# A change to a kernel

A Trainium2 kernel in raw Bass. Each change is traced through the code before it is run; then its result is given, and at the end why.

## The inputs

From the reference program:

~~~python
kernel_name = 'mk_early_fusion_d1_tok_img1024_r4_550f61'
~~~

The reference program's inputs, by name, type and shape:

~~~text
x: float32 [16, 3, 256, 256]
txt: float32 [16, 128, 256]
L0_tok_scharr: float32 [2, 1, 3, 3]
L0_attn_qkv_w: float32 [768, 256]
L0_attn_qkv_b: float32 [768]
L0_attn_proj_w: float32 [256, 256]
L0_attn_proj_b: float32 [256]
L0_ffn_gate_w: float32 [8, 256]
L0_ffn_gate_b: float32 [8]
L0_ffn_w1: float32 [8, 256, 352]
L0_ffn_b1: float32 [8, 352]
L0_ffn_w3: float32 [8, 256, 352]
L0_ffn_b3: float32 [8, 352]
L0_ffn_w2: float32 [8, 352, 256]
L0_ffn_b2: float32 [8, 256]
L0_ffn_sw1: float32 [256, 352]
L0_ffn_sb1: float32 [352]
L0_ffn_sw3: float32 [256, 352]
L0_ffn_sb3: float32 [352]
L0_ffn_sw2: float32 [352, 256]
L0_ffn_sb2: float32 [256]
~~~

## The kernel

This version passes the check below. Parts that the changes do not touch are left out, as marked.

~~~python
from contextlib import ExitStack
import concourse.bass as bass
from concourse import mybir
F32 = mybir.dt.float32
F16 = mybir.dt.float16
U32 = mybir.dt.uint32
I32 = mybir.dt.int32
ALU = mybir.AluOpType
ACT = mybir.ActivationFunctionType
AX = mybir.AxisListType.X
P = 128
IMG = 256
C = 256
KC = C // P
# ... lines 15 to 20 left out
HID = 352
HC = 3
HLAST = HID - 2 * P
TW = 2 * P
TILES_PER = 4
# ... lines 26 to 30 left out
BLK = 8
# ... lines 32 to 36 left out
def need(eng, sem, value):
    if not (isinstance(value, int) and value <= 0):
        eng.wait_ge(sem, value)
def program(nc, x, txt, scharr, qkv_w, qkv_b, proj_w, proj_b, gate_w, gate_b, w1, b1, w3, b3, w2, b2,
# ... lines 41 to 43 left out
    E = w1.shape[0]
    EA = E + 1
# ... lines 46 to 48 left out
    NT = tile_count(B * N, E)
    NW = KC * HID
    xs_d = nc.dram_tensor("xs_scratch", (E * REGION, C), F32, kind="Internal").ap()
    ys_d = nc.dram_tensor("ys_scratch", (NT * TW, C), F32, kind="Internal").ap()
# ... lines 53 to 55 left out
    with ExitStack() as ctx:
# ... lines 57 to 59 left out
        before = sb("before", [P, E, E])
# ... lines 61 to 64 left out
        bias1 = sb("bias1", [P, HC, EA])
        bias3 = sb("bias3", [P, HC, EA])
# ... lines 67 to 75 left out
        tile_no = sb("tile_no", [1, NT])
# ... lines 77 to 82 left out
        tile_red = sb("tile_red", [1, 4, NT])
        tile_tab = sb("tile_tab", [1, 2, NT], I32)
        w1_h = sb("w1_h", [P, EA, KC, HID], F16)
        w1_l = sb("w1_l", [P, EA, KC, HID], F16)
        w3_h = sb("w3_h", [P, EA, KC, HID], F16)
        w3_l = sb("w3_l", [P, EA, KC, HID], F16)
        w2_h = sb("w2_h", [P, EA, HC, C], F16)
        w2_l = sb("w2_l", [P, EA, HC, C], F16)
        with ExitStack() as pa:
            def sa(name, shape, dt=F32):
                return pa.enter_context(nc.sbuf_tensor(name, shape, dt))
            stage = sa("stage", [P, 2 * NW + HC * C])
            nat = stage[:, 0:8 * C].rearrange("p (j c) -> p j c", c=C)
# ... lines 96 to 149 left out
            rows_b1 = flat[0:EA, 8 * P:11 * P].rearrange("p (c n) -> p c n", c=HC)
            rows_b3 = flat[0:EA, 11 * P:14 * P].rearrange("p (c n) -> p c n", c=HC)
# ... lines 152 to 155 left out
            h1 = sa("h1", [P, T, C])
            xn2 = sa("xn2", [P, 2, T, C])
            x2 = sa("x2", [P, 2, KC, N], F16)
            lgs = sa("lgs", [P, T, E])
            rmax = sa("rmax", [P, T])
            rex = sa("rex", [P, T, E])
            rsum = sa("rsum", [P, T])
            rinv = sa("rinv", [P, T])
            score = sa("score", [P, T, E])
            biased = sa("biased", [P, T, E])
            cmp1 = sa("cmp1", [P, T, E, E])
            cmp2 = sa("cmp2", [P, T, E, E])
            rank = sa("rank", [P, T, E])
            pick = sa("pick", [P, T, 2, E])
            pickw = sa("pickw", [P, T, 2, E])
            chosen = sa("chosen", [P, T, E], F16)
            chosen_n = sa("chosen_n", [P, E])
            slot = sa("slot", [P, T, E])
            slot_f = sa("slot_f", [P, T, 2])
            idx = sa("idx", [P, T, 2], U32)
        with ExitStack() as pe_:
            def se(name, shape, dt=F32):
                return pe_.enter_context(nc.sbuf_tensor(name, shape, dt))
            x2c = se("x2c", [P, 2, 2, KC, N], F16)
            h1c = se("h1c", [P, 2, T, C])
            u3 = se("u3", [P, 2, N])
            yg = se("yg", [P, 2, T, 2, C])
            acc = se("acc", [P, 2, T, C])
            hT_h = se("hT_h", [P, 2, HC, N], F16)
            hT_l = se("hT_l", [P, 2, HC, N], F16)
            tile_cmp = se("tile_cmp", [1, NT, E])
            tile_mul = se("tile_mul", [1, NT, E])
            moved = se("moved", [P, E, B * T, 2])
            b2b = se("b2b", [P, E, C])
            xg = se("xg", [P, 2, 2, C])
            xe_h = se("xe_h", [P, 2, KC, TW], F16)
            xe_l = se("xe_l", [P, 2, KC, TW], F16)
            yo = se("yo", [P, 2, 2, C])
# ... lines 194 to 199 stand in the diff
            "bias_done", "filt_done", "chain", "w_in", "w_hi", "w_lo",
            "x_in", "txt_in", "gsum", "gsum0", "gray", "gray_hi", "gray_lo", "gray_z", "gray_st", "strip", "conv", "edge", "hp", "var1", "rst1", "xn1", "xT", "xTh", "xTl",
            "qk", "q_bias", "q_rows", "vps", "vaug", "q_hi", "k_hi", "q_lo", "k_lo", "smax", "mx", "mxT", "av_half", "aug", "st", "exp", "av",
            "vz", "nwt1", "nwt2", "nws1", "nws2", "nmr1", "nmr2", "lnv1", "lnv2", "lnd", "rd", "aof", "aoh", "aol", "pj", "h1", "var2", "rst2", "xn2", "xT2", "x2h", "x2l",
            "lg", "lgs", "rexp", "chosen", "pos", "rt", "pp", "idx", "h1s", "h1_out", "x2_out", "scat",
            "stat1", "stat2",
            "total", "padidx", "padsc", "tab", "tabc",
# ... lines 207 to 213 stand in the diff
        LATE = B - EARLY
        def mm3(out_ap, lh, ll, rh, rl, start, stop):
            nc.tensor.matmul(out_ap, lh, rh, start=start, stop=False)
            nc.tensor.matmul(out_ap, lh, rl, start=False, stop=False)
            return nc.tensor.matmul(out_ap, ll, rh, start=False, stop=stop)
        def row(v):
            return v.rearrange("(a n) -> a n", a=1)
        def rows_of(c):
            return P if c < HC - 1 else HLAST
        def bank_tiles(k):
# ... lines 224 to 229 stand in the diff
        def images(eng, body):
            for i in range(B):
                body(i, i % 2, i >= 1, i >= 2, i >= 3, i == B - 1)
        def after_next(i):
            return not (isinstance(i, int) and i + 2 >= B)
        def groups(eng, count, body, per=2, value=None):
            def group(j, end, size=per):
                seen = {}
                def read(at):
                    if at not in seen:
                        seen[at] = value(j + at)
                    return seen[at]
                for k in range(size):
                    body(j + k, k % 2, end and k == size - 1, *([lambda d, k=k: read(k + d)] if value else []))
            whole = (count - 1) // per
            group(0, False)
            with eng.Fori(1, whole) as u:
                group(per * u, False)
            group(per * whole, True, count - per * whole)
        def in_slot(n, par):
            return 8 * n + 8 * (2 - par)
        @block.sync
        def _(sp):
            def load_x(n):
                need(sp, s["gray_lo"], n)
                for f in range(2):
                    sp.dma_start(xin[:, f], x_r[n, f]).then_inc(s["x_in"], 16)
            def load_txt(n):
                need(sp, s["hp"], n)
                need(sp, s["xn1"], n)
                sp.dma_start(h[:, 2, :], txt[n]).then_inc(s["txt_in"], 16)
            def gray_out(n):
                sp.wait_ge(s["gray_lo"], n + 1)
                for a in range(2):
                    sp.dma_start(gray_d[a, 1:IMG + 1, :].rearrange("(f p) w -> p f w", p=P), gray_hl[:, a]).then_inc(s["gray_st"], 16)
            def strips(n):
                sp.wait_ge(s["gray_st"], 64 + 32 * n + 32)
                need(sp, s["conv"], 2 * n)
                for a in range(2):
                    for dx in range(3):
                        line = gray_d[a, 0:DXR, dx:dx + IMG]
                        src = bass.AP(tensor=line.tensor, offset=line.offset, ap=[line.ap[0], [32 * (IMG + 2), BLK], [1, IMG]])
                        sp.dma_start(strip[DXR * dx:DXR * (dx + 1), a], src).then_inc(s["strip"], 16)
            load_x(0)
            sp.wait_ge(s["q_rows"], 1)
            for part in (0, 32):
                sp.dma_start(bias_f[part:part + 1, :], row(qkv_b[0:C])).then_inc(s["consts_f"], 16)
            sp.dma_start(filt[:, :, :].rearrange("p j n -> p (j n)"), scharr.rearrange("a b c d -> b (a c d)").to_broadcast([P, 18])).then_inc(s["consts_f"], 16)
            for dst, src in ((sel, k_sel), (own_dx, k_own_dx)):
                sp.dma_start(dst[:], src).then_inc(s["consts_f"], 16)
            sp.wait_ge(s["gray_z"], 1)
            for a in range(2):
                sp.dma_start(gray_d[a, 0:1, :], gray_hl[0:1, a, 0, :]).then_inc(s["gray_st"], 16)
                sp.dma_start(gray_d[a, IMG + 1:IMG + 4, :], gray_hl[0:3, a, 0, :]).then_inc(s["gray_st"], 16)
            sp.dma_start(nat[:, 0:6, :], qkv_w.rearrange("(j p) c -> p j c", p=P)).then_inc(s["nat_in"], 16)
            sp.dma_start(ident[:], k_ident).then_inc(s["nat_in"], 16)
            sp.dma_start(nat[:, 6:8, :], proj_w.rearrange("(j p) c -> p j c", p=P)).then_inc(s["nat_in"], 16)
            sp.dma_start(gate_n[:, :], gate_w).then_inc(s["nat_in"], 16)
            sp.dma_start(rows_qb[:, :], qkv_b.rearrange("(j p) -> j p", p=P)).then_inc(s["nat_in"], 16)
            sp.wait_ge(s["pads"], 2)
            for dst, be, bs in ((rows_b1, b1, sb1), (rows_b3, b3, sb3)):
                f = dst[:, :, :].rearrange("e c p -> e (c p)")
                sp.dma_start(f[0:E, 0:HID], be).then_inc(s["rb_in"], 16)
                sp.dma_start(f[E:EA, 0:HID], row(bs)).then_inc(s["rb_in"], 16)
            gray_out(0)
            strips(0)
            load_txt(0)
            for dst, src in ((parity, k_parity), (mask_a, k_mask_a), (mask_t, k_mask_t)):
                sp.dma_start(dst[:], src).then_inc(s["consts"], 16)
            load_x(1)
            for dst, src in ((aug_k, k_aug_k), (mx, k_turn_c)):
                sp.dma_start(dst[:], src).then_inc(s["consts"], 16)
            for dst, src in ((bv, row(qkv_b[2 * C:3 * C])), (pb, row(proj_b)), (sb2b, row(sb2)), (gb, row(gate_b))):
                sp.dma_start(dst[:, :], src.to_broadcast([P, src.shape[1]])).then_inc(s["consts2"], 16)
            for dst, src in ((before, k_before), (tri, k_tri), (ebase, k_ebase), (tile_no, k_tile)):
                sp.dma_start(dst[:], src).then_inc(s["consts2"], 16)
            sp.wait_ge(s["strip"], 96)
            gray_out(1)
            load_x(2)
# ... lines 309 to 322 stand in the diff
            def store_x2(n):
                need(sp, s["x2l"], n + 1)
                sp.dma_start(x2_d[n], x2[:, :, :, :]).then_inc(s["x2_out"], 16)
            sp.wait_ge(s["setup_t"], 1)
            stage_in(E, 0)
            stage_in(0, 1)
            def body(i, par, back1, back2, back3, last):
                if i + 2 < B:
                    gray_out(i + 2)
                if i + 3 < B:
                    load_x(i + 3)
                if i + 2 < B:
                    strips(i + 2)
                if back2:
                    store_x2(i - 2)
                if i + 2 < B:
# ... lines 339 to 348 stand in the diff
            images(sp, body)
            sp.wait_ge(s["conv"], 2 * B)
            sp.wait_ge(s["h1_out"], 16 * EARLY)
            for n in range(EARLY):
                sp.dma_start(h1c[:, n], h1_d[n]).then_inc(s["eh"], 16)
            store_x2(B - 2)
            store_x2(B - 1)
            def rows(dram, r):
                return dram[bass.ds(r, TW), :].rearrange("(t p) d -> p t d", p=P)
            sp.wait_ge(s["total"], 1)
            sp.wait_ge(s["padidx"], 1)
            for e in range(E):
                behind = sp.value_load(pad_row[0:1, e:e + 1], min_val=0, max_val=E * REGION - TW)
                sp.dma_start(rows(xs_d, behind), zrow[:, :].rearrange("p (a c) -> p a c", a=1).to_broadcast([P, 2, C])).then_inc(s["padsc"], 16)
            sp.wait_ge(s["scat"], 96 * B)
            sp.wait_ge(s["padsc"], 16 * E)
            sp.wait_ge(s["tab"], 1)
            def load_tile(j, par, used):
                need(sp, s["xT3"], used)
                first = sp.value_load(tile_tab[0:1, 1, bass.ds(j, 1)], min_val=0, max_val=E * REGION - TW)
                sp.dma_start(xg[:, par], rows(xs_d, first)).then_inc(s[f"xg{par}"], 16)
            load_tile(0, 0, 0)
            load_tile(1, 1, 0)
# ... lines 372 to 380 stand in the diff
                sp.dma_start(x2c[:, par], x2_d[image_of(n)]).then_inc(s[f"cx{par}"], 16)
            def load_h1(n, par):
                need(sp, s["cacc"], 3 * n - 3)
                sp.dma_start(h1c[:, par], h1_d[image_of(n)]).then_inc(s[f"ch{par}"], 16)
            def image_of(m):
                return m + EARLY if not isinstance(m, int) or m < LATE else m - LATE
            sp.wait_ge(s["x2_out"], 16 * B)
            sp.wait_ge(s["h1_out"], 16 * B)
            sp.wait_ge(s["est"], 16 * EARLY)
            sp.wait_ge(s["eup"], 6 * EARLY)
            for m in range(2):
                load_x2(m, m)
                load_h1(m, m)
            def send(m, par):
                sp.wait_ge(s["cdone"], m + 1)
                sp.dma_start(out_r[image_of(m)], acc[:, par]).then_inc(s[f"co{par}"], 16)
            def body_c(m, par, last):
                if not isinstance(m, int) or m + 2 < LATE:
                    load_x2(m + 2, par)
                load_h1(m + 2, par)
                send(m, par)
            groups(sp, LATE, body_c)
            for m in range(LATE, B):
                send(m, m % 2)
            sp.wait_ge(s["co0"], 16 * (B // 2))
            sp.wait_ge(s["co1"], 16 * (B // 2))
        @block.tensor
        def _(pe):
            pe.wait_ge(s["nat_in"], 80)
            pe.wait_ge(s["rb_in"], 64)
            def turn(slot, in_, n):
                return nc.tensor.transpose(ps[:, slot // 4, P * (slot % 4):P * (slot % 4) + n], in_, ident[0:n, 0:n])
            for j in range(8):
                for k in range(KC):
                    turn(j * KC + k, nat[:, j, k * P:(k + 1) * P], P)
            for k in range(KC):
                turn(16 + k, gate_n[:, k * P:(k + 1) * P], E)
            turn(18, rows_qb[:, :], 6)
            for c in range(HC):
                turn(20 + c, rows_b1[:, c, :], EA)
                last = turn(24 + c, rows_b3[:, c, :], EA)
# ... lines 422 to 436 left out
            def turn_rows(src, sem, free=None):
                for k in range(KC):
                    if k == 1 and free is not None:
                        pe.wait_ge(s["h1"], free)
                    for t in range(T):
                        last = nc.tensor.transpose(ps[:, FB + k, t * P:(t + 1) * P], src[:, t, k * P:(k + 1) * P], ident[:, :])
# ... lines 443 to 634 left out
                smax(i, 3)
                attention(i, 2)
                masks_and_turn(i, 3)
                if not back1:
                    lows(1, 0)
                    conv(2, 0)
                elif not last:
                    pe.wait_ge(s["q_lo"], 4 * i + 6)
                if i + 2 < B:
                    conv(i + 2, 1)
                scores(i, 3)
                if i + 2 < B:
                    pe.wait_ge(s["edge"], 2 * i + 6)
                if not last:
                    pe.wait_ge(s["k_lo"], 2 * i + 3)
                else:
                    pe.wait_ge(s["h1"], 2 * i)
                if back1:
                    front_x2(i - 1)
            def early_up(k):
                c = k % HC
                m = rows_of(c)
                if c == 0:
                    pe.wait_ge(s["ex"], 16 * EARLY)
                need(pe, s["eprod"], k - 1)
                for j, (wh, wl) in enumerate(((w3_h, w3_l), (w1_h, w1_l))):
                    for kc in range(KC):
                        last = mm3(ps[0:m, 2 * (k % 2) + j, 0:N], wh[:, E, kc, c * P:c * P + m], wl[:, E, kc, c * P:c * P + m],
                                   x2c[:, k // HC, 0, kc, :], x2c[:, k // HC, 1, kc, :], kc == 0, kc == KC - 1)
                    last.then_inc(s["eup"], 1)
            def early_down(n, t):
                d = T * n + t
                if t == 0:
                    pe.wait_ge(s["ehl"], HC * n + HC)
                need(pe, s["eacc"], d - 1)
                for c in range(HC):
                    m = rows_of(c)
                    r = slice(t * P, (t + 1) * P)
                    last = mm3(ps[:, 4 + d % 2, 0:C], hT_h[0:m, n, c, r], hT_l[0:m, n, c, r], w2_h[0:m, E, c, :], w2_l[0:m, E, c, :], c == 0, c == HC - 1)
# ... lines 674 to 680 stand in the diff
            pe.wait_ge(s["pp"], B - 2)
            gate(B - 2)
            pe.wait_ge(s["lgs"], B - 1)
            project(B - 1, range(T))
            early_up(1)
            early_up(2)
            pe.wait_ge(s["h1"], 2 * B)
            position(B - 2)
            early_up(3)
            pe.wait_ge(s["pp"], B - 1)
            front_x2(B - 1)
            early_up(4)
            pe.wait_ge(s["x2l"], B)
            gate(B - 1)
            early_up(5)
            pe.wait_ge(s["lgs"], B)
            position(B - 1)
            pe.wait_ge(s["pp"], B)
            nc.tensor.matmul(ps[:, FB + 1, TOT:TOT + E], tri[:, 1, :], counts[:, :], start=True, stop=True).then_inc(s["total"], 1)
            for n in range(EARLY):
                for t in range(T):
                    early_down(n, t)
            pe.wait_ge(s["tab"], 1)
            pe.wait_ge(s["eprod"], HC * EARLY)
            pe.wait_ge(s["eacc"], T * EARLY)
            def turn_tile(n, par, nth):
                pe.wait_ge(s[f"xg{par}"], nth)
                need(pe, s["xel"], n - 1)
                for t in range(2):
                    for k in range(KC):
                        last = nc.tensor.transpose(ps[:, 6 + par, k * TW + t * P:k * TW + (t + 1) * P], xg[:, par, t, k * P:(k + 1) * P], ident[:, :])
                last.then_inc(s["xT3"], 1)
            def up(n, par, c, e, xh, xl, width, names):
                m = rows_of(c)
                need(pe, s[names["prod"]], 3 * n + c - 1)
                o = (par + c) % 2
                for j, (wh, wl) in enumerate(((w3_h, w3_l), (w1_h, w1_l))):
                    for k in range(KC):
                        wv = [a[:, e, k, c * P:c * P + m] if isinstance(e, int) else
                              a[:, bass.ds(e, 1), k, c * P:c * P + m].rearrange("p a n -> p (a n)") for a in (wh, wl)]
                        last = mm3(ps[0:m, 2 * o + j, 0:width], wv[0], wv[1], xh[:, k, :], xl[:, k, :], k == 0, k == KC - 1)
                    last.then_inc(s[names["up"]], 1)
            def down(n, par, t, e, names):
                for c in range(HC):
                    m = rows_of(c)
                    r = slice(t * P, (t + 1) * P)
                    wv = [a[0:m, e, c, :] if isinstance(e, int) else
                          a[0:m, bass.ds(e, 1), c, :].rearrange("p a n -> p (a n)") for a in (w2_h, w2_l)]
                    last = mm3(ps[:, 4 + t, 0:C], hT_h[0:m, par, c, r], hT_l[0:m, par, c, r], wv[0], wv[1], c == 0, c == HC - 1)
                last.then_inc(s[names["yps"]], 1)
            def expert(j):
                return pe.value_load(tile_tab[0:1, 0, bass.ds(j, 1)], min_val=0, max_val=E - 1)
            NB = dict(prod="prod", up="up", yps="yps")
            turn_tile(0, 0, 16)
# ... lines 735 to 745 stand in the diff
                    turn_tile(j + 2, par, in_slot(j + 2, par))
                e = expert_of(0)
                pe.wait_ge(s["hl"], 3 * j + 3)
                need(pe, s["yo"], 2 * j - 1)
                down(j, par, 0, e, NB)
                if not last:
                    for c in range(1, HC):
                        up(j + 1, 1 - par, c, e1, xe_h[:, 1 - par], xe_l[:, 1 - par], TW, NB)
                need(pe, s["yo"], 2 * j)
                down(j, par, 1, e, NB)
            groups(pe, NT, body_b, TILES_PER, expert)
            NC = dict(prod="cprod", up="cup", yps="cyps")
            pe.wait_ge(s["yo"], 2 * NT)
            pe.wait_ge(s["prod"], 3 * NT)
            pe.wait_ge(s["cx0"], 16)
            for c in range(HC):
                up(0, 0, c, E, x2c[:, 0, 0], x2c[:, 0, 1], N, NC)
            def body_c(n, par, last):
                if not last:
                    pe.wait_ge(s[f"cx{1 - par}"], in_slot(n + 1, 1 - par))
                for t in range(T):
                    if not last:
                        up(n + 1, 1 - par, t, E, x2c[:, 1 - par, 0], x2c[:, 1 - par, 1], N, NC)
                    if t == 0:
                        pe.wait_ge(s["chl"], 3 * n + 3)
                    need(pe, s["cacc"], 3 * n + t - 2)
                    down(n, par, t, E, NC)
            groups(pe, LATE, body_c)
        @block.scalar
        def _(act):
            nc.scalar.preload_act_table_set("natural_log_exp_and_others")
            def gray_high(n):
                act.wait_ge(s["gray"], n + 1)
                act.wait_ge(s["gray_st"], 64 + 32 * n)
                nc.scalar.copy(gray_hl[:, 0, :, 1:IMG + 1], gray).then_inc(s["gray_hi"], 1)
            gray_high(0)
            act.wait_ge(s["nat_in"], 80)
            act.wait_ge(s["ones"], 1)
            nc.scalar.copy(ident_h[:, :], ident[:, :]).then_inc(s["ident_h"], 1)
            act.wait_ge(s["setup_t"], 1)
            for j in range(8):
                for k in range(KC):
                    at = j * KC + k
                    dst = qkvT_h[:, k, j * P:(j + 1) * P] if j < 6 else projT_h[:, k, (j - 6) * P:(j - 5) * P]
                    nc.scalar.mul(dst, ps[:, at // 4, P * (at % 4):P * (at % 4 + 1)], SCALE if j < 2 else 1.0)
            nc.scalar.copy(gateT_h[:, :, :], ps[:, 4, 0:KC * P].rearrange("p (k n) -> p k n", k=KC)[:, :, 0:E]).then_inc(s["setup_h"], 1)
            nc.scalar.copy(bias1[:, :, :], ps[:, 5, 0:HC * P].rearrange("p (c n) -> p c n", c=HC)[:, :, 0:EA]).then_inc(s["bias_done"], 1)
            nc.scalar.copy(bias3[:, :, :], ps[:, 6, 0:HC * P].rearrange("p (c n) -> p c n", c=HC)[:, :, 0:EA]).then_inc(s["bias_done"], 1)
# ... lines 794 to 803 left out
            def norm_rows(n, k, src, dst, done):
                act.wait_ge(s["nmr" + str(k + 1)], n + 1)
                for t in range(T):
                    last = nc.scalar.activation(dst[:, t, :], src[:, t, :], ACT.Identity, scale=nwt[:, k, t:t + 1], bias=nmr[:, k, t:t + 1])
# ... lines 808 to 904 left out
            def early_bias(k):
                c = k % HC
                m = rows_of(c)
                act.wait_ge(s["eup"], 2 * k + 1)
                need(act, s["eprod"], k - 1)
                nc.scalar.activation(u3[0:m, k % 2, :], ps[0:m, 2 * (k % 2), 0:N], ACT.Identity, bias=bias3[0:m, c, E:E + 1]).then_inc(s["eu3"], 1)
            def early_silu(k):
                n, c = k // HC, k % HC
                m = rows_of(c)
                act.wait_ge(s["eprod"], k + 1)
                nc.scalar.activation(hT_h[0:m, n, c, :], prd_e[0:m, k, :], ACT.Silu)
                nc.scalar.activation(prd_e[0:m, k, :], prd_e[0:m, k, :], ACT.Silu).then_inc(s["esilu"], 1)
# ... lines 917 to 927 left out
            for k in range(HC * EARLY):
                early_silu(k)
            act.wait_ge(s["ehl"], HC * EARLY)
            act.wait_ge(s["eyps"], T * EARLY)
            act.wait_ge(s["tab"], 1)
            def up_bias(n, par, c, e, width, nm):
# ... lines 934 to 937 left out
                bias = bias3[0:m, c, e:e + 1] if isinstance(e, int) else bias3[0:m, c, bass.ds(e, 1)]
# ... lines 939 to 950 left out
            def up_all(n, par, e, width, nm, next_high=None):
# ... lines 952 to 954 left out
                for c in range(1, HC):
                    up_bias(n, par, c, e, width, nm)
                    up_silu(n, par, c - 1, width, nm)
                up_silu(n, par, HC - 1, width, nm)
# ... lines 959 to 966 left out
            def body_b(j, par, last, expert_of):
                if not last:
                    one_tile(j + 1, 1 - par, expert_of(1), None if isinstance(j, int) and j + 2 >= NT else (j + 2, par))
            groups(act, NT, body_b, TILES_PER, expert)
            act.wait_ge(s["hl"], 3 * NT)
# ... lines 972 to 976 left out
            groups(act, LATE, body_c)
        @block.vector
        def _(dve):
# ... lines 980 to 1139 left out
            def route_choice(n):
# ... lines 1141 to 1150 left out
                then(nc.vector.tensor_reduce(wts[:, bass.ds(n * T, T), :] if not isinstance(n, int) else wts[:, n * T:(n + 1) * T, :],
# ... lines 1152 to 1169 left out
            def places(n):
# ... lines 1171 to 1173 left out
                then(nc.vector.tensor_copy(place[:, bass.ds(n * T, T), :] if not isinstance(n, int) else place[:, n * T:(n + 1) * T, :],
# ... lines 1175 to 1238 left out
            def early_times(k):
                c = k % HC
                m = rows_of(c)
                dve.wait_ge(s["eup"], 2 * k + 2)
                dve.wait_ge(s["eu3"], k + 1)
                nc.vector.scalar_tensor_tensor(prd_e[0:m, k, :], ps[0:m, 2 * (k % 2) + 1, 0:N], bias1[0:m, c, E:E + 1], u3[0:m, k % 2, :],
                                               ALU.add, ALU.mult).then_inc(s["eprod"], 1)
            def early_low(k):
                n, c = k // HC, k % HC
                m = rows_of(c)
                dve.wait_ge(s["esilu"], k + 1)
                nc.vector.tensor_tensor(hT_l[0:m, n, c, :], prd_e[0:m, k, :], hT_h[0:m, n, c, :], ALU.subtract).then_inc(s["ehl"], 1)
            def early_sum(n, t):
                dve.wait_ge(s["eyps"], T * n + t + 1)
                if n == 0 and t == 0:
                    dve.wait_ge(s["eh"], 16 * EARLY)
                nc.vector.tensor_tensor(acc[:, n, t, :], ps[:, 4 + (T * n + t) % 2, 0:C], h1c[:, n, t, :], ALU.add).then_inc(s["eacc"], 1)
# ... lines 1256 to 1285 left out
            for k in range(HC):
# ... lines 1287 to 1294 left out
            wide = [1, NT, E]
# ... lines 1296 to 1311 left out
            for k in range(HC, HC * EARLY):
# ... lines 1313 to 1316 left out
            def times(n, par, c, e, width, nm):
# ... lines 1318 to 1322 left out
                bias = bias1[0:m, c, e:e + 1] if isinstance(e, int) else bias1[0:m, c, bass.ds(e, 1)]
# ... lines 1324 to 1335 left out
            def tile_out(n, par, t, e):
                dve.wait_ge(s["yps"], 2 * n + t + 1)
                if t == 0 and not (isinstance(n, int) and n < 2):
# ... lines 1339 to 1345 left out
            e0 = expert(0)
            for c in range(HC):
                times(0, 0, c, e0, TW, "")
                hidden_low(0, 0, c, TW, "")
            def body_b(j, par, last, expert_of):
                if not last:
                    e1 = expert_of(1)
                    times(j + 1, 1 - par, 0, e1, TW, "")
                    if not (isinstance(j, int) and j + 2 >= NT):
# ... lines 1355 to 1357 left out
                if not last:
                    hidden_low(j + 1, 1 - par, 0, TW, "")
                    times(j + 1, 1 - par, 1, e1, TW, "")
                    times(j + 1, 1 - par, 2, e1, TW, "")
# ... lines 1362 to 1371 left out
            groups(dve, NT, body_b, TILES_PER, expert)
            def image_of(m):
                return m + EARLY if not isinstance(m, int) or m < LATE else m - LATE
            def fetch_idx(n, par):
                if not (isinstance(n, int) and n < 2):
                    dve.wait_ge(s[f"g{par}"], 6 * in_slot(n - 2, par))
                i = image_of(n)
                nc.vector.tensor_copy(idxc[:, par], dest[:, i * T:(i + 1) * T, :] if isinstance(i, int) else dest[:, bass.ds(i * T, T), :]
# ... lines 1380 to 1382 left out
            dve.wait_ge(s["silu"], 3 * NT)
            dve.wait_ge(s["est"], 16 * EARLY)
            for c in range(HC):
                times(0, 0, c, E, N, "c")
                hidden_low(0, 0, c, N, "c")
            def body_c(n, par, last):
                for t in range(T):
# ... lines 1390 to 1392 left out
                    if t == 0:
                        dve.wait_ge(s[f"ch{par}"], in_slot(n, par))
                        if not (isinstance(n, int) and n < 2):
# ... lines 1396 to 1401 left out
                if not isinstance(n, int) or n + 2 < B:
                    fetch_idx(n + 2, par)
            def combine(n, par, base):
                dve.wait_ge(s[f"g{par}"], 6 * in_slot(n, par))
                i = image_of(n)
                for k in range(2):
                    for t in range(T):
                        w = wts[:, i * T + t:i * T + t + 1, k] if isinstance(i, int) else wts[:, bass.ds(i * T + t, 1), k]
# ... lines 1410 to 1414 left out
            groups(dve, LATE, body_c)
# ... lines 1416 to 1420 left out
        def _(pool):
# ... lines 1422 to 1424 left out
                return nc.gpsimd.tensor_tensor(one_p[:, gates[-1]:gates[-1] + 1], zero[:, :], zero[:, :], ALU.add)
            nc.gpsimd.memset(v_pad[:, :, :, :], 0.0).then_inc(s["vz"], 1)
            pool.wait_ge(s["ones"], 1)
            def to_gray(n):
                pool.wait_ge(s["x_in"], 32 * n + 32)
                gate()
                nc.gpsimd.tensor_scalar(gray, gray, GRAY_R, None, ALU.mult)
                nc.gpsimd.tensor_scalar(xin[:, :, 2], xin[:, :, 2], GRAY_B, None, ALU.mult).then_inc(s["gsum"], 1)
                pool.wait_ge(s["gsum"], 2 * n - 1)
                nc.gpsimd.tensor_tensor(gray, gray, xin[:, :, 1], ALU.add).then_inc(s["gsum"], 1)
                pool.wait_ge(s["gsum"], 2 * n)
                nc.gpsimd.tensor_tensor(gray, gray, xin[:, :, 2], ALU.add).then_inc(s["gray"], 1)
            def plus_bias(n, par):
                pool.wait_ge(s["edge"], 2 * n + 2)
                pool.wait_ge(s["txt_in"], 16 * n + 16)
                need(pool, s["h1"], 2 * n - 2)
                nc.gpsimd.tensor_tensor(hp[:, par], h[:, :, :], pb[:, :].rearrange("p (a c) -> p a c", a=1).to_broadcast([P, T, C]),
                                        ALU.add).then_inc(s["hp"], 1)
            def shared_bias(n):
                pool.wait_ge(s["xn2"], n + 1)
                nc.gpsimd.tensor_tensor(h1[:, :, :], h1[:, :, :], sb2b[:, :].rearrange("p (a c) -> p a c", a=1).to_broadcast([P, T, C]),
                                        ALU.add).then_inc(s["h1s"], 1)
            def ao_low(n, ch):
                pool.wait_ge(s["aoh"], 2 * n + ch + 1)
                need(pool, s["pj"], 2 * n)
                nc.gpsimd.tensor_tensor(aoT_l[:, ch, :], aof[:, :], aoT_h[:, ch, :], ALU.subtract).then_inc(s["aol"], 1)
            def gray_low(n):
                pool.wait_ge(s["gray_hi"], n + 1)
                nc.gpsimd.tensor_tensor(gray_hl[:, 1, :, 1:IMG + 1], gray, gray_hl[:, 0, :, 1:IMG + 1], ALU.subtract).then_inc(s["gray_lo"], 1)
            def scatter(n, par):
                pool.wait_ge(s["idx"], (PP_ + 1) * (n + 1))
                gate()
                for t in range(T):
                    for k in range(2):
                        nc.gpsimd.indirect_dma_start(out=xs_d, out_offset=bass.IndirectOffsetOnAxis(ap=idx[:, t, k:k + 1], axis=0),
                                                     in_=xn2[:, par, t, :], in_offset=None).then_inc(s["scat"], 16)
            def weights_in(e):
                a1, a3, a2 = (sw1, sw3, sw2) if e == E else (w1[e], w3[e], w2[e])
                for hi, src in ((w1_h[:, e], a1.rearrange("(k p) n -> p k n", p=P)), (w3_h[:, e], a3.rearrange("(k p) n -> p k n", p=P)),
# ... lines 1464 to 1472 stand in the diff
                                                ).then_inc(s["w_lo"], 1)
                else:
                    nc.gpsimd.tensor_tensor(w2_l[:, e, 0:2], d[:, 2 * NW:2 * NW + 2 * C].rearrange("p (k n) -> p k n", k=2), w2_h[:, e, 0:2], ALU.subtract
                                            ).then_inc(s["w_lo"], 1)
                    nc.gpsimd.tensor_tensor(w2_l[0:HLAST, e, 2], d[0:HLAST, 2 * NW + 2 * C:2 * NW + 3 * C], w2_h[0:HLAST, e, 2], ALU.subtract
                                            ).then_inc(s["w_lo"], 1)
            PP_ = 4
            def body(i, par, back1, back2, back3, last):
                if not back1:
                    to_gray(2)
                if back1:
                    ao_low(i - 1, 1)
                if i + 2 < B:
                    gray_low(i + 2)
                if back3:
                    scatter(i - 3, 1 - par)
                if not last:
                    plus_bias(i + 1, 1 - par)
# ... lines 1491 to 1504 stand in the diff
            pool.wait_ge(s["setup_t"], 1)
            weights_in(E)
            pool.wait_ge(s["consts2"], 16 * N_CONST2)
            pool.wait_ge(s["consts"], 16 * N_CONST)
            plus_bias(0, 0)
            weights_split(E, 0, 0)
            weights_split(E, 0, 1)
            weights_in(0)
            images(pool, body)
            ao_low(B - 1, 1)
            scatter(B - 3, (B - 3) % 2)
            scatter(B - 2, (B - 2) % 2)
            scatter(B - 1, (B - 1) % 2)
            shared_bias(B - 1)
            for n in range(EARLY):
                pool.wait_ge(s["eacc"], T * n + T)
                gate().then_inc(s["egated"], 1)
# ... lines 1522 to 1533 stand in the diff
                pool.wait_ge(s["idxc"], n + 1)
                need(pool, s["cdone"], n - 1)
                need(pool, s["gated"], n)
                gate().then_inc(s["gated"], 1)
                for t in range(T):
                    for k in range(2):
                        nc.gpsimd.indirect_dma_start(out=yg[:, par, t, k, :], out_offset=None, in_=ys_d,
                                                     in_offset=bass.IndirectOffsetOnAxis(ap=idxc[:, par, t, k:k + 1], axis=0)
                                                     ).then_inc(s[f"g{par}"], 16)
            gather(0, 0)
            def body_c(n, par, last):
                if not last:
                    gather(n + 1, 1 - par)
            groups(pool, B, body_c)
_INS = ['x', 'txt', 'L0_tok_scharr', 'L0_attn_qkv_w', 'L0_attn_qkv_b', 'L0_attn_proj_w', 'L0_attn_proj_b',
        'L0_ffn_gate_w', 'L0_ffn_gate_b', 'L0_ffn_w1', 'L0_ffn_b1', 'L0_ffn_w3', 'L0_ffn_b3', 'L0_ffn_w2', 'L0_ffn_b2',
        'L0_ffn_sw1', 'L0_ffn_sb1', 'L0_ffn_sw3', 'L0_ffn_sb3', 'L0_ffn_sw2', 'L0_ffn_sb2']
def shape_constants(B, T, E):
    import numpy as np
    heads, window, p = HEADS, WINDOW, P
    i = np.arange(p)
    eye = np.eye(p, dtype=np.float32)
    sel = np.zeros((p, 3, 32), np.float32)
    own_dx = np.zeros((p, 3), np.float32)
    for dx in range(3):
        own_dx[DXR * dx:DXR * (dx + 1), dx] = 1
        for dy in range(3):
            for y in range(32):
                sel[DXR * dx + y + dy, dy, y] = 1
    base = 2.0 ** (-2.0 ** (-(np.log2(heads) - 3)))
    slopes = (np.float64(base) ** np.arange(1, heads + 1, dtype=np.float32)).astype(np.float32).astype(np.float64)
    off = -30000.0
    n = i[:, None]
    m = i[None, :] + HALF * (n // HALF) - window
    ok = (m <= n) & (n - m < window)
    ok = np.stack([ok & (m >= 0), ok], axis=1)
    mask_a = np.where(ok[:, None], slopes[None, :, None, None] * (m - n)[:, None, None, :], off).astype(np.float16)
    m = i[:, None]
# ... lines 1572 to 1597 left out
    before = np.broadcast_to((np.arange(E)[None, :] < np.arange(E)[:, None]).astype(np.float32), (p, E, E)).copy()
# ... lines 1599 to 1623 left out
~~~

## The check

Each version is built for the chip and then run in the instruction-level simulator with its race detector on. The run must end, and the outputs must be finite and agree with the reference within bounds. A version can fail by a data race, a semaphore race, a deadlock, NaN or inf, wrong values, a read of memory that it has not written, or a refusal by the build. The simulator fills memory that was never written with NaN and refuses most reads of bytes that still belong to an earlier tile.

## Change 1, to the kernel above

~~~diff
--- before.py
+++ after.py
@@ -194,6 +194,7 @@
             idxc = se("idxc", [P, 2, T, 2], U32)
             prd = se("prd", [P, 2, N])
             hs = se("hs", [P, 2, N])
+            stage_b = se("stage_b", [P, 3, 2 * NW + HC * C])
             prd_e = yg[:, :, :, :, :].rearrange("p a t k c -> p (a t k c)").rearrange("p (j n) -> p j n", n=N)
         s = {n: ctx.enter_context(nc.semaphore(n)) for n in (
             "consts", "consts2", "consts_f", "nat_in", "rb_in", "pads", "ones", "ident_h", "setup_t", "setup_h", "setup_l",
@@ -207,7 +208,7 @@
             "xg0", "xg1", "xT3", "xeh", "xel", "up", "u3", "prod", "silu", "hl", "yps", "yo", "st0", "st1",
             "cx0", "cx1", "ch0", "ch1", "idxc", "g0", "g1", "cup", "cu3", "cprod", "csilu", "chl", "cyps", "gated", "bgated",
             "cacc", "cfirst", "cdone", "co0", "co1",
-            "ex", "eh", "eup", "eu3", "eprod", "esilu", "ehl", "eyps", "eacc", "egated", "est")}
+            "ex", "eh", "eup", "eu3", "eprod", "esilu", "ehl", "eyps", "eacc", "egated", "est", "wb0", "wb1", "wb2", "wb_last")}
         N_CONST, N_CONST2 = 5, 8
         EARLY = 2
         TOT = N + T * E
@@ -224,6 +225,8 @@
             return ps[:, FB + k, :].rearrange("p (t d) -> p t d", t=2) if k == 0 else ps[:, FB + 1:FB + 2, 0:C]
         def own_half(v):
             return bass.AP(tensor=v.tensor, offset=v.offset, ap=[v.ap[0], v.ap[1], [4 * HD, HEADS // 2], [3 * HD, 2], [1, HD]])
+        def stage_of(e):
+            return stage if e in (E, 0) else stage_b[:, (e - 1) % 3]
         block = ctx.enter_context(nc.Block())
         x_r = x.rearrange("b c (f p) w -> b f p c w", p=P)
         out_r = out.rearrange("b (t p) d -> b p t d", p=P)
@@ -309,14 +312,14 @@
             strips(1)
             load_txt(1)
             def stage_in(e, nth):
-                need(sp, s["w_lo"], 4 * nth)
+                need(sp, s["w_lo"], 4 * nth if e in (E, 0) else 4 * (e - 2) + 4 if e > 3 else 0)
                 a1, a3, a2 = (sw1, sw3, sw2) if e == E else (w1[e], w3[e], w2[e])
-                d = stage
+                d = stage_of(e)
                 for dst, src in ((d[:, 0:NW].rearrange("p (k n) -> p k n", k=KC), a1.rearrange("(k p) n -> p k n", p=P)),
                                  (d[:, NW:2 * NW].rearrange("p (k n) -> p k n", k=KC), a3.rearrange("(k p) n -> p k n", p=P)),
                                  (d[:, 2 * NW:2 * NW + 2 * C].rearrange("p (k n) -> p k n", k=2), a2[0:2 * P].rearrange("(k p) n -> p k n", p=P)),
                                  (d[0:HLAST, 2 * NW + 2 * C:2 * NW + 3 * C], a2[2 * P:])):
-                    sp.dma_start(dst, src).then_inc(s["w_in"], 16)
+                    sp.dma_start(dst, src).then_inc(s["w_in" if e in (E, 0) else f"wb{(e - 1) % 3}"], 16)
             def store_h1(n):
                 need(sp, s["h1s"], n + 1)
                 sp.dma_start(h1_d[n], h1[:, :, :]).then_inc(s["h1_out"], 16)
@@ -339,10 +342,8 @@
                     load_txt(i + 2)
                 if back1:
                     store_h1(i - 1)
-                if i + 1 < E:
-                    stage_in(i + 1, i + 2)
                 if i == B - 2:
-                    sp.wait_ge(s["w_lo"], 4 * EA)
+                    sp.wait_ge(s["w_lo"], 8)
                     sp.wait_ge(s["x2_out"], 16 * EARLY)
                     for n in range(EARLY):
                         sp.dma_start(x2c[:, n], x2_d[n]).then_inc(s["ex"], 16)
@@ -372,9 +373,13 @@
             store_h1(B - 1)
             for e in range(E):
                 sp.dma_start(b2b[:, e, :], b2[e:e + 1, :].to_broadcast([P, C])).then_inc(s["tabc"], 16)
+            for e in range(1, 4):
+                stage_in(e, e + 1)
             def body_b(j, par, last):
                 if not (isinstance(j, int) and j + 2 >= NT):
                     load_tile(j + 2, par, j + 1)
+                if isinstance(j, int) and 1 <= j <= 3:
+                    stage_in(j + 3, j + 4)
             groups(sp, NT, body_b, TILES_PER)
             def load_x2(n, par):
                 need(sp, s["cup"], 6 * n - 6)
@@ -674,7 +679,7 @@
                 last.then_inc(s["eyps"], 1)
             images(pe, body)
             attention(B - 1, 3)
-            pe.wait_ge(s["w_lo"], 4 * EA)
+            pe.wait_ge(s["w_lo"], 4)
             pe.wait_ge(s["x2l"], B - 1)
             position(B - 3)
             early_up(0)
@@ -735,11 +740,13 @@
             turn_tile(1, 1, 16)
             pe.wait_ge(s["xel"], 1)
             e0 = expert(0)
+            pe.wait_ge(s["w_lo"], 4 * e0 + 8)
             for c in range(HC):
                 up(0, 0, c, e0, xe_h[:, 0], xe_l[:, 0], TW, NB)
             def body_b(j, par, last, expert_of):
                 if not last:
                     e1 = expert_of(1)
+                    pe.wait_ge(s["w_lo"], 4 * e1 + 8)
                     pe.wait_ge(s["xel"], j + 2)
                     up(j + 1, 1 - par, 0, e1, xe_h[:, 1 - par], xe_l[:, 1 - par], TW, NB)
                 if not (isinstance(j, int) and j + 2 >= NT):
@@ -1464,9 +1471,12 @@
                                 (w2_h[:, e, 0:2], a2[0:2 * P].rearrange("(k p) n -> p k n", p=P)), (w2_h[0:HLAST, e, 2], a2[2 * P:])):
                     pool.dma_start(hi, src).then_inc(s["w_hi"], 16)
             def weights_split(e, nth, half):
-                d = stage
+                d = stage_of(e)
                 if half == 0:
-                    pool.wait_ge(s["w_in"], 64 * (nth + 1))
+                    if e in (E, 0):
+                        pool.wait_ge(s["w_in"], 64 * (nth + 1))
+                    else:
+                        pool.wait_ge(s["wb_last" if e == E - 1 else f"wb{(e - 1) % 3}"], 64 * (1 if e == E - 1 else (e - 1) // 3 + 1))
                     pool.wait_ge(s["w_hi"], 64 * (nth + 1))
                     for w_h, w_l, at in ((w1_h, w1_l, 0), (w3_h, w3_l, NW)):
                         nc.gpsimd.tensor_tensor(w_l[:, e], d[:, at:at + NW].rearrange("p (k n) -> p k n", k=KC), w_h[:, e], ALU.subtract
@@ -1491,14 +1501,14 @@
                 if i + 3 < B:
                     to_gray(i + 3)
                 ao_low(i, 0)
-                if i < E:
-                    weights_split(i, i + 1, 0)
+                if i == 0:
+                    weights_split(0, 1, 0)
                 if back1:
                     shared_bias(i - 1)
-                if i < E:
-                    weights_split(i, i + 1, 1)
-                    if i + 1 < E:
-                        weights_in(i + 1)
+                if i == 0:
+                    weights_split(0, 1, 1)
+                if i + 1 < E:
+                    weights_in(i + 1)
             gray_low(0)
             to_gray(1)
             gray_low(1)
@@ -1522,12 +1532,29 @@
                 pool.wait_ge(s["egated"], n + 1)
                 pool.dma_start(h1_d[n], acc[:, n]).then_inc(s["est"], 16)
             pool.wait_ge(s["tab"], 1)
+            def weights_late(e):
+                for half in range(2):
+                    weights_split(e, e + 1, half)
+            weights_late(1)
+            weights_late(2)
             def body_b(j, par, last):
                 pool.wait_ge(s["yo"], 2 * j + 2)
                 need(pool, s["bgated"], j)
                 gate().then_inc(s["bgated"], 1)
                 pool.dma_start(ys_d[bass.ds(j * TW, TW), :].rearrange("(t p) d -> p t d", p=P), yo[:, par]).then_inc(s[f"st{par}"], 16)
-            groups(pool, NT, body_b)
+                if isinstance(j, int) and j < 4:
+                    weights_late(j + 3)
+                    if j == 1:
+                        pool.wait_ge(s["w_lo"], 4 * 4 + 8)
+                        d, e = stage_of(E - 1), E - 1
+                        for dst, src in ((d[:, 0:NW].rearrange("p (k n) -> p k n", k=KC), w1[e].rearrange("(k p) n -> p k n", p=P)),
+                                         (d[:, NW:2 * NW].rearrange("p (k n) -> p k n", k=KC), w3[e].rearrange("(k p) n -> p k n", p=P)),
+                                         (d[:, 2 * NW:2 * NW + 2 * C].rearrange("p (k n) -> p k n", k=2), w2[e][0:2 * P].rearrange("(k p) n -> p k n", p=P)),
+                                         (d[0:HLAST, 2 * NW + 2 * C:2 * NW + 3 * C], w2[e][2 * P:])):
+                            pool.dma_start(dst, src).then_inc(s["wb_last"], 16)
+                    if j == 3:
+                        weights_late(E - 1)
+            groups(pool, NT, body_b, TILES_PER)
             pool.wait_ge(s["st0"], 16 * ((NT + 1) // 2))
             pool.wait_ge(s["st1"], 16 * (NT // 2))
             def gather(n, par):
~~~

### Trace

1. Hunks in the diff's order.
 - `stage_b` is added: `[P, 3, 2*NW + HC*C]` F32, last in `pe_`.
 - Semaphores `wb0`, `wb1`, `wb2`, `wb_last` are added.
 - `stage_of(e)` gives `stage` for E and 0, else slot `(e-1)%3` of `stage_b`.
 - `stage_in` has a new `w_lo` threshold, destination and semaphore.
 - SP image body: the `stage_in(i+1, i+2)` call goes; the wait before the `x2c` loads falls from `4*EA` to 8.
 - SP after `b2b`: `stage_in(1..3)`; at tiles 1 to 3, `stage_in(4..6)`.
 - PE: the wait before `early_up(0)` falls to 4; waits `4*e0+8` and `4*e1+8` are added.
 - Pool `weights_split`: `wb*` waits for late experts; the `w_hi` wait is unchanged.
 - Pool image body: only expert 0 is split, but `weights_in(i+1)` still runs for every `i+1 < E`.
 - Pool tiles: `weights_late(1..6)`, own loads for E-1 on `wb_last`, and `TILES_PER` for the group size.

2. Space. NW = 2*352 = 704, so one slot is 2*704 + 768 = 2176 floats, 8704 B, and three are 26112 B. The full total cannot be formed, because many allocations are left out. The six weight arrays take 4*EA*1408 + 2*EA*1536 B; with EA = 9 that is 78336 B. About 208 KiB per partition is usable, and the visible `pe_` tiles plus `stage_b` come to about 100 KB with T = 3. No overflow shows.

3. What is E? `weights_late(1)`, `(2)`, then `j+3` for j = 0..3 gives 3..6, then E-1. The sequence is complete with E = 8, which the following numbers use.

4. Is `stage_b` reused too early? `w_lo` gains 4 per split, in the order E, 0, 1, 2 and so on: 4, 8, 12, 16. `stage_in(4)` waits `4*(4-2)+4` = 12, which is the end of split 1, the previous user of slot 0. Experts 5 and 6 wait 16 and 20, after splits 2 and 3. Expert 7 uses slot 0 again and Pool waits `4*4+8` = 24, the end of split 4. Every reuse is guarded.

5. Are the stage loads counted soundly? Expert 1 adds 64 to `wb0`, and expert 4 is issued only after split 1 consumed that 64, so its target 128 has one possible filling. `wb1` (2, 5) and `wb2` (3, 6) work alike. Expert 7 alone feeds `wb_last`. Each slot has its own counter, so these waits are exact.

6. Does lowering the SP wait to 8 expose `stage`? `pe_` opens after `pa` has closed, so `x2c` can take the bytes of `stage`. Of the expert weights only E and 0 now use `stage`, and their splits end at `w_lo` = 8. PE's 4 covers the shared expert, the only one `early_up` and `early_down` read. Those hold.

7. Does `stage_b` overlay something in `pa` still live at `stage_in(1)`? SP has passed `scat`, `padsc` and `tab`, but `store_h1(B - 1)` is issued shortly before and is not visibly waited for there. Whether `h1` shares bytes with `stage_b` depends on addresses whose allocations are left out. This cannot be decided.

8. Can the tile phase deadlock? Before tile 0, Pool splits 1 and 2. After tile 0's `yo` it splits 3, after tile 1's it splits 4 and loads 7, after tile 2's 5, after tile 3's 6 and 7. PE in body 0 needs tile 1's expert. If every expert has at least one tile, that is at most 1, available at `w_lo` 12; body 1 needs at most expert 2, and so on. SP's `stage_in(4)` at j = 1 waits for 12, already reached before Pool's tile loop. The first group's `j` is a Python integer from 0 to 3 on both engines, so the conditionals emit there. No cycle shows.

9. Is a wait on `4*e1 + 8` usable? `need` already passes loop expressions to `wait_ge`, and `e1` is a `value_load` result. `w_lo` is raised by Pool alone, and 4e+8 is the end of split e. No objection shows.

10. Now `w_hi`. `weights_in(e)` issues four Pool DMAs, each `.then_inc(s["w_hi"], 16)`. The split waits `pool.wait_ge(s["w_hi"], 64 * (nth + 1))` with nth = e+1. Before the change, `weights_in(i + 1)` stood after `weights_split(i, ...)`, whose half 0 waited for the full count so far, so only one group of four was ever outstanding. What replaces that?

11. Run the new loop. Before `images`: E and 0 are issued, with only E waited for; 128 increments can arrive. At i = 0, the split of 0 waits 128, exact, then `weights_in(1)` is issued (total 192). At i = 1 nothing waits on `w_hi` in the printed body, and `weights_in(2)` is issued (256). At i = 2 it is 3 (320). At i = 6 it is 7 (576). In these iterations the printed waits are on `edge`, `aoh`, `xn2` and such; after i = 0 none is on `w_hi` itself.

12. The first late consumer is `weights_late(1)`, which waits `w_hi >= 192`. Up to 576 can have been added by then: 128 from E and 0, and the 64 it needs from any of 28 DMAs. Expert 2's four transfers meet it just as well as expert 1's, as can partial increments from several. Split 2 at 256, 3 at 320, up to 6 at 512 have the same defect. Only expert 7's 576 is the whole total.

13. Does issuing all from the Pool queue order them? The Trainium skill, in "DMA: Bandwidth & Descriptors", says completion is not FIFO per issuing engine, that two DMAs on one engine are not ordered in their writes, and that DMAs in flight sharing one semaphore can let a wait pass before the earlier one has landed; it asks for one semaphore per in-flight slot. So 192 does not identify expert 1's data. Long elapsed time before the tile phase is not an order.

14. What lies behind that wait? `tensor_tensor(w_l[:, e], d[...], w_h[:, e], ALU.subtract)` reads `w1_h[:, 1]`, and PE later reads it behind `w_lo` only, so PE inherits the gap. Is there another link? The `wb0` wait covers the F32 copy in `stage_b`, another transfer from SP. The left-out lines could hold a further `w_hi` wait on another engine, but the printed Pool path between issue and split has none.

15. Weighing. The counting on `w_lo` and `wb*` holds, and the overlay in step 7 stays open. The fault that the code itself shows is `w_hi`: seven groups may be outstanding on one counter while intermediate thresholds are awaited. The unordered read of `w1_h[:, 1]` follows from it, but the wait that different increments can meet comes first. The forecast is a semaphore race at `weights_late(1)`.

Verdict before the run: it fails with a semaphore race (chance of passing: 8 in 100).

### Result

The version passed the check. It also gave the right result on a Trainium2 chip.

## Why change 1 passed

A near version failed with a semaphore race:

~~~text
SemaphoreRace: Pool (I-24372) waits for semaphore $114 w_in >= 192, which can be met by SP (I-590) (incremented it to 144), SP (I-591) (incremented it to 160), SP (I-592) (incremented it to 176), SP (I-593) (incremented it to 192) and also by SP (I-598) (incremented it to 272), SP (I-599) (incremented it to 288), SP (I-600) (incremented it to 304), SP (I-601) (incremented it to 320): on hardware the wait may pass after either.
~~~

From that version to this one:

~~~diff
--- before.py
+++ after.py
@@ -209,5 +209,5 @@
             "cx0", "cx1", "ch0", "ch1", "idxc", "g0", "g1", "cup", "cu3", "cprod", "csilu", "chl", "cyps", "gated", "bgated",
             "cacc", "cfirst", "cdone", "co0", "co1",
-            "ex", "eh", "eup", "eu3", "eprod", "esilu", "ehl", "eyps", "eacc", "egated", "est")}
+            "ex", "eh", "eup", "eu3", "eprod", "esilu", "ehl", "eyps", "eacc", "egated", "est", "wb0", "wb1", "wb2", "wb_last")}
         N_CONST, N_CONST2 = 5, 8
         EARLY = 2
@@ -320,5 +320,5 @@
                                  (d[:, 2 * NW:2 * NW + 2 * C].rearrange("p (k n) -> p k n", k=2), a2[0:2 * P].rearrange("(k p) n -> p k n", p=P)),
                                  (d[0:HLAST, 2 * NW + 2 * C:2 * NW + 3 * C], a2[2 * P:])):
-                    sp.dma_start(dst, src).then_inc(s["w_in"], 16)
+                    sp.dma_start(dst, src).then_inc(s["w_in" if e in (E, 0) else f"wb{(e - 1) % 3}"], 16)
             def store_h1(n):
                 need(sp, s["h1s"], n + 1)
@@ -1474,5 +1474,8 @@
                 d = stage_of(e)
                 if half == 0:
-                    pool.wait_ge(s["w_in"], 64 * (nth + 1))
+                    if e in (E, 0):
+                        pool.wait_ge(s["w_in"], 64 * (nth + 1))
+                    else:
+                        pool.wait_ge(s["wb_last" if e == E - 1 else f"wb{(e - 1) % 3}"], 64 * (1 if e == E - 1 else (e - 1) // 3 + 1))
                     pool.wait_ge(s["w_hi"], 64 * (nth + 1))
                     for w_h, w_l, at in ((w1_h, w1_l, 0), (w3_h, w3_l, NW)):
@@ -1549,5 +1552,5 @@
                                          (d[:, 2 * NW:2 * NW + 2 * C].rearrange("p (k n) -> p k n", k=2), w2[e][0:2 * P].rearrange("(k p) n -> p k n", p=P)),
                                          (d[0:HLAST, 2 * NW + 2 * C:2 * NW + 3 * C], w2[e][2 * P:])):
-                            pool.dma_start(dst, src).then_inc(s["w_in"], 16)
+                            pool.dma_start(dst, src).then_inc(s["wb_last"], 16)
                     if j == 3:
                         weights_late(E - 1)
~~~

The riskiest point is Pool's `w_hi` wait. `weights_in(1)` to `weights_in(7)` are issued without an intervening split, yet `weights_late(1)` waits only for 192.

The likely protection is a chain. Pool first waits for `wb0` at 64. SP feeds `wb0` in `stage_in(1)`, issued only after `sp.wait_ge(s["scat"], 96 * B)`, the full scatter total. `scatter(B - 1, (B - 1) % 2)` follows every `weights_in` on Pool's queue. The Trainium skill's DMA page says that all 16 engines post a software-generated DMA's increment, and that each increment lands only after that engine's earlier writes. So all the `w_hi` transfers have landed by then.

No such chain separates the loads of experts 1, 2 and 3: SP issues them back to back. In the near version they all raised `w_in`. The message shows 192 met by I-590 to I-593 (expert 1 by count) or by I-598 to I-601 (expert 3). The line `s["w_in" if e in (E, 0) else f"wb{(e - 1) % 3}"]` and the matching Pool wait give each slot its own counter. Expert 4 reuses `wb0` only after `w_lo` reaches 12, and expert 7 has `wb_last`. The rule on shared semaphores stands in both message and skill page.

The trace in hindsight. Step 14 went wrong in finding no other link. Its sentence "The `wb0` wait covers the F32 copy in `stage_b`, another transfer from SP." is true, but it took the wait only for what it counts and did not ask what SP had waited for before issuing that transfer. Step 7 had already listed `scat` as passed. Joined to the position of `scatter(B - 1, ...)` after `images(pool, body)`, that orders every `w_hi` transfer before the split.

Steps 12 and 13 therefore claim too much: by that chain 576 has been reached, not merely may have been, when 192 is tested. The gap that step 14 lets PE inherit, and the semaphore race and unordered read of `w1_h[:, 1]` that step 15 forecasts, fall with them. Step 13 quoted the non-FIFO rule but omitted the strongly ordered increment beside it.

Step 5 was right, and names what the near version lacked. Step 8 rests on every expert having a tile. If the first tiles skipped to expert 3, PE would await 20 before tile 0's `down`, while Pool awaits tile 0's `yo`; such an input was not run.

To carry over. When several DMA groups share a counter and a consumer awaits an intermediate value, check whether an earlier wait on that path already implies that all of them landed, including what the issuer of an awaited DMA had itself waited for. Where loads are issued back to back with no such chain, look for one semaphore per slot.
